# A change to a kernel

A Trainium2 kernel in raw Bass. Each change is traced through the code before it is run; then its result is given, and at the end why.

## The inputs

From the reference program:

~~~python
kernel_name = 'mk_decoder_preln_d1_seqx_r4_e64f81'
~~~

The reference program's inputs, by name, type and shape:

~~~text
x: float32 [8, 256, 512]
ctx_2048: float32 [8, 256, 512]
L0_attn_Wq: float32 [512, 512]
L0_attn_Wk: float32 [512, 128]
L0_attn_Wv: float32 [512, 128]
L0_attn_Wo: float32 [512, 512]
L0_xattn_ssm_kernel: float32 [32, 512]
L0_xattn_D: float32 [32]
L0_ffn_w_gate: float32 [2048, 512]
L0_ffn_w_up: float32 [2048, 512]
L0_ffn_w_down: float32 [512, 2048]
L0_ffn_subln_weight: float32 [2048]
~~~

## The kernel

This version passes the check below. Parts that the changes do not touch are left out, as marked.

~~~python
from contextlib import ExitStack
import concourse.bass as bass
from concourse import mybir
ALU = mybir.AluOpType
ACT = mybir.ActivationFunctionType
AX = mybir.AxisListType
BF16 = mybir.dt.bfloat16
F32 = mybir.dt.float32
I32 = mybir.dt.int32
P = 128
B, T, C = 8, 256, 512
TT = T // P
CK = C // P
HKV, G, DH = 4, 4, 32
HQ = HKV * G
NV = TT * HKV
H2, HD = 32, 8
L = C
LB = L // P
PAIRS = HD * (HD + 1) // 2
KROW = 640
FF = 2048
NT = B * TT
WCH = 12
LN_EPS, RMS_EPS, SUB_EPS, Q_EPS = 1e-5, 1.1920929e-07, 1e-6, 1e-5
RSQRT_GUESS = float(0x5F3759DF)
MAGIC = 12582912.0
def pair_at(i):
    return i * HD - i * (i - 1) // 2
class Signal:
    def __init__(self, sem, per):
        self.sem, self.per = sem, per
    def at(self, turn, n):
        return turn * self.per + n
def wait(eng, signal, turn, n):
    eng.wait_ge(signal.sem, signal.at(turn, n))
def apart(eng):
    eng.nop(nofuse=True)
def spread(ap, n):
    return ap[:, :, None].broadcast_to([ap.shape[0], ap.shape[1], n])
def attention(nc, ctx, m, x, wq, wv, wo, ssm, dskip, wall, krows):
    def sb(name, shape, dt=F32):
        return ctx.enter_context(nc.sbuf_tensor(name, shape, dt))
    def sig(name, per=1):
        return Signal(ctx.enter_context(nc.semaphore(name)), per)
# ... lines 46 to 50 left out
    xn, xt = sb("xn", [P, TT, C]), sb("xt", [P, CK, T])
# ... lines 52 to 64 left out
    S, TB, MB = m.ps[:, 0:4, :], m.ps[:, 4:6, :], m.ps[:, 6:8, :]
# ... lines 66 to 82 left out
    def _(sp):
        xv = x.rearrange("b (t p) c -> p (b t) c", p=P)
        sp.dma_start(m.x[:, 0:TT, :], xv[:, 0:TT, :]).then_inc(d_x0.sem, 16)
        sp.dma_start(wq_s[:], wq.rearrange("(k p) n -> p k n", p=P)).then_inc(d_w.sem, 16)
        sp.dma_start(wv_s[:], wv.rearrange("(k p) n -> p k n", p=P)).then_inc(d_w.sem, 16)
        sp.dma_start(m.x[:, TT:, :], xv[:, TT:, :]).then_inc(d_x.sem, 16)
        sp.dma_start(kp[:, P - 1:P - 1 + L], ssm).then_inc(d_k.sem, 16)
        sp.dma_start(dk[:], dskip.rearrange("(h o) -> h o", o=1)).then_inc(d_k.sem, 16)
        sp.dma_start(wo_s[:], wo.rearrange("(k p) n -> p k n", p=P)).then_inc(d_w.sem, 16)
        sp.wait_ge(c_kp.sem, 1)
        sp.wait_ge(c_pad.sem, 2)
        sp.dma_start(krows[:, :], kp[:]).then_inc(d_kp.sem, 16)
        for r in range(2):
            sp.dma_start(wst[:, r, :], wall[r]).then_inc(d_ws[r].sem, 16)
        with sp.Fori(2, 7) as i:
            for r in range(2):
                wait(sp, s_abs, i - 2, r + 1)
                sp.dma_start(wst[:, r, :], wall[bass.ds((i - 1) * 2 + r, 1)].rearrange("o p n -> (o p) n")
                             ).then_inc(d_ws[r].sem, 16)
        sp.wait_ge(d_kp.sem, 16)
    @block.tensor
    def _(pe):
        def a_front(i, first):
            for t in range(TT):
                wait(pe, s_xn, i, t + 1)
                if not first:
                    if isinstance(i, int) and i == 1:
                        wait(pe, s_qte, 0, 2)
                    else:
                        wait(pe, s_q2e, i - 2, t + 1)
                for k in range(CK):
                    mm = pe.transpose(TB[:, t, k * P:(k + 1) * P], xn[:, t, k * P:(k + 1) * P], m.ident[:])
                mm.then_inc(s_xt.sem, 1)
        def a_qv(i, first):
            wait(pe, s_xte, i, 2)
            if first:
                pe.wait_ge(d_w.sem, 48)
            for t in range(TT):
                for k in range(CK):
                    mm = pe.matmul(TB[:, 0, t * P:(t + 1) * P], xt[:, k, t * P:(t + 1) * P], wv_s[:, k, :],
                                   start=(k == 0), stop=(k == CK - 1))
            mm.then_inc(s_v.sem, 1)
            for t in range(TT):
                for k in range(CK):
                    mm = pe.matmul(MB[:, t, :], xt[:, k, t * P:(t + 1) * P], wq_s[:, k, :],
                                   start=(k == 0), stop=(k == CK - 1))
                mm.then_inc(s_q.sem, 1)
        def a_back(i):
            for t in range(TT):
                wait(pe, s_qn, i, t + 1)
                if t == 0:
                    wait(pe, s_vn, i, 1)
                for k in range(CK):
                    mm = pe.transpose(TB[:, t, k * P:(k + 1) * P], qn[:, t, k * P:(k + 1) * P], m.ident[:])
                mm.then_inc(s_qt.sem, 1)
            for t in range(TT):
                mm = pe.transpose(MB[:, 0, t * P:(t + 1) * P], vn[:, t, :], m.ident[:])
            mm.then_inc(s_ktp.sem, 1)
        def scores(i):
            wait(pe, s_qte, i, 2)
            wait(pe, s_kte, i, 1)
            for n in range(16):
                s, gp, kv = n // 8, n // 4 % 2, n % 4
                if n >= 2:
                    wait(pe, s_e, i, n - 1)
                pe.matmul(S[:, n % 2, :], kt[:, kv, s * P:(s + 1) * P], qt[:, 2 * gp:2 * gp + 2, :],
                          start=True, stop=True).then_inc(s_sc.sem, 1)
        def q2_transpose(i, has_next=True):
            for t in range(TT):
                wait(pe, s_xn2, i, t + 1)
                if has_next:
                    wait(pe, s_qte, i + 1, t + 1)
                else:
                    wait(pe, s_q2e, i - 1, t + 1)
                for k in range(CK):
                    mm = pe.transpose(TB[:, t, k * P:(k + 1) * P], xn2[:, t, k * P:(k + 1) * P], m.ident[:])
                mm.then_inc(s_q2t.sem, 1)
        def pv(i):
            wait(pe, s_e, i, 16)
            wait(pe, s_vo, i, 1)
            for first, sig_ in ((0, s_den), (2, s_pv)):
                for gp in range(2):
                    for s in range(TT):
                        for kv in range(HKV):
                            mm = pe.matmul(S[kv * DH:(kv + 1) * DH, first + gp, :],
                                           vo[:, s, kv * DH:(kv + 1) * DH] if first else m.ones[:, 0:DH],
                                           pt[:, s, kv, gp * C:(gp + 1) * C],
                                           start=(s == 0), stop=(s == TT - 1))
                    mm.then_inc(sig_.sem, 1)
        def project(i):
            for t in range(TT):
                wait(pe, s_y, i, 2)
                for k in range(CK):
                    mm = pe.matmul(S[:, 2 + t, :], yt[:, k, t * P:(t + 1) * P], wo_s[:, k, :],
                                   start=(k == 0), stop=(k == CK - 1))
                mm.then_inc(s_wo.sem, 1)
        def turn(i, has_prev=True, has_next=True):
            scores(i)
            if has_prev:
                q2_transpose(i - 1)
            if has_next:
                a_front(i + 1, False)
            pv(i)
            if has_next:
                a_qv(i + 1, False)
            project(i)
            if has_next:
                a_back(i + 1)
# ... lines 191 to 194 left out
        turn(0, has_prev=False)
# ... lines 196 to 200 left out
    def _(act):
        def a_front(i):
            for t in range(TT):
                wait(act, s_xt, i, t + 1)
                act.copy(xt[:, :, t * P:(t + 1) * P], TB[:, t, :].rearrange("p (k t) -> p k t", k=CK)
                         ).then_inc(s_xte.sem, 1)
            wait(act, s_v, i, 1)
            act.activation(sq[:, 0:TT * P], TB[:, 0, 0:TT * P], ACT.Square).then_inc(s_sq.sem, 1)
            act.copy(vn.rearrange("p t n -> p (t n)"), TB[:, 0, 0:TT * P]).then_inc(s_vn.sem, 1)
            for t in range(TT):
                wait(act, s_q, i, t + 1)
                act.activation(sq[:, TT * P + t * C:TT * P + (t + 1) * C], MB[:, t, :], ACT.Square
                               ).then_inc(s_sq.sem, 1)
        def a_back(i):
            wait(act, s_ktp, i, 1)
            for kv in range(HKV):
                r = slice(kv * DH, (kv + 1) * DH)
                last = act.copy(kt[r, kv, :], MB[r, 0, 0:T])
            last.then_inc(s_kte.sem, 1)
        def exponentials(i):
            for n in range(16):
                s, gp, kv = n // 8, n // 4 % 2, n % 4
                wait(act, s_sc, i, n + 1)
                c = s * HKV + kv
                act.activation(pt[:, s, kv, gp * C:(gp + 1) * C], S[:, n % 2, :],
                               ACT.Exp, scale=rqk[:, c:c + 1]).then_inc(s_e.sem, 1)
        def q2_out(i):
            for t in range(TT):
                wait(act, s_q2t, i, t + 1)
                act.copy(m.qo.rearrange("p l b n -> p l (b n)")[:, :, bass.ds(i * T + t * P, P)],
                         TB[:, t, :].rearrange("p (k t) -> p k t", k=CK)).then_inc(s_q2e.sem, 1)
        def project(i, has_prev):
            for t in range(TT):
                wait(act, s_wo, i, t + 1)
                if t == 0 and has_prev:
                    wait(act, s_sso, i - 1, 2)
                elif t == 1:
                    wait(act, s_sso, i, 1)
                act.activation(osq[:], S[:, 2 + t, :], ACT.Square, accum_out=sso[:, t:t + 1]
                               ).then_inc(s_sso.sem, 1)
        def weight_sums(i):
            for r in range(2):
                act.wait_ge(d_ws[r].sem, i * 16)
                act.activation(wst[:, r, :], wst[:, r, :], ACT.Abs,
                               accum_out=m.wabs[:, bass.ds((i - 1) * 2 + r, 1)]).then_inc(s_abs.sem, 1)
        def turn(i, has_prev=True, has_next=True, middle=False):
            exponentials(i)
            if has_prev:
                q2_out(i - 1)
            if has_next:
                a_front(i + 1)
            project(i, has_prev)
            if has_next:
                a_back(i + 1)
            if middle:
                weight_sums(i)
# ... lines 257 to 259 left out
        turn(0, has_prev=False)
# ... lines 261 to 265 left out
    def _(dve):
        def row(i, t):
            return m.x[:, bass.ds(i * TT + t, 1), :].rearrange("p o c -> p (o c)")
        def layer_norm_stats(i, stats, mv, ve, bn, agg, var):
            apart(dve)
            for t in range(TT):
                nc.vector.bn_stats(stats[:, t, :], row(i, t)).then_inc(bn.sem, 1)
            for t in range(TT):
                wait(dve, bn, i, t + 1)
                apart(dve)
                nc.vector.bn_aggr(mv[:, t, :], stats[:, t, :]).then_inc(agg.sem, 1)
            wait(dve, agg, i, 2)
            nc.vector.tensor_scalar(ve[:], mv[:, :, 1], LN_EPS, None, ALU.add).then_inc(var.sem, 1)
        def a_front(i):
            layer_norm_stats(i, stats, mv, ve1, s_bn1, s_mv1, s_ve1)
            wait(dve, s_rs1, i, 1)
            for t in range(TT):
                nc.vector.tensor_scalar(xn[:, t, :], row(i, t), mv[:, t, 0:1], rs1[:, t:t + 1],
                                        ALU.subtract, ALU.mult).then_inc(s_xn.sem, 1)
        def a_mid(i, first=False):
            for part, (lo, hi) in enumerate(((0, NV + HQ), (NV + HQ, NV + 2 * HQ))):
                v, n, r = ve2[:, lo:hi], nt[:, lo:hi], rqk[:, lo:hi]
                wait(dve, s_sq, i, part + 2)
                nc.vector.tensor_reduce(ssq[:, lo:hi], sq[:, lo * DH:hi * DH].rearrange("p (n d) -> p n d", d=DH),
                                        AX.X, ALU.add).then_inc(s_ssq.sem, 1)
                wait(dve, s_ssq, i, part + 1)
                nc.vector.tensor_scalar(v, ssq[:, lo:hi], 1.0 / DH, RMS_EPS, ALU.mult, ALU.add
# ... lines 293 to 302 left out
                for k in range(3):
# ... lines 304 to 307 left out
                    wait(dve, s_nr, i, at + 3 * k + 4)
                    nc.vector.scalar_tensor_tensor(r, n, 1.5, r, ALU.add, ALU.mult).then_inc(s_nr.sem, 1)
                wait(dve, s_nr, i, at + 11)
                nc.vector.tensor_tensor(qn[:, part, :].rearrange("p (h d) -> p h d", d=DH),
# ... lines 312 to 314 left out
        def a_back(i):
            for t in range(TT):
                wait(dve, s_qt, i, t + 1)
                nc.vector.tensor_copy(qt[:, :, t * P:(t + 1) * P], TB[:, t, :].rearrange("p (k t) -> p k t", k=CK)
                                      ).then_inc(s_qte.sem, 1)
        def head_norm(i, first):
            for gp in range(2):
                wait(dve, s_den, i, gp + 1)
                if gp == 0 and not first:
                    wait(dve, s_y, i - 1, 2)
                nc.vector.reciprocal(rden[:, gp * C:(gp + 1) * C], S[:, gp, :]).then_inc(s_rd.sem, 1)
            for gp in range(2):
                wait(dve, s_pv, i, gp + 1)
                wait(dve, s_rd, i, gp + 1)
                nc.vector.tensor_tensor(yt[:, 2 * gp:2 * gp + 2, :].rearrange("p g t -> p (g t)"), S[:, 2 + gp, :],
                                        rden[:, gp * C:(gp + 1) * C], ALU.mult).then_inc(s_y.sem, 1)
        def residual(i):
            wait(dve, s_sso, i, 2)
            nc.vector.tensor_scalar(ve3[:], sso[:], 1.0 / C, RMS_EPS, ALU.mult, ALU.add).then_inc(s_ve3.sem, 1)
            wait(dve, s_ro, i, 1)
            for t in range(TT):
                nc.vector.scalar_tensor_tensor(row(i, t), S[:, 2 + t, :], ro[:, t:t + 1], row(i, t),
                                               ALU.mult, ALU.add).then_inc(s_x1.sem, 1)
            wait(dve, s_x1, i, 2)
            layer_norm_stats(i, stats2, mv2, ve4, s_bn2, s_mv2, s_ve4)
            wait(dve, s_rs4, i, 1)
            for t in range(TT):
                nc.vector.tensor_scalar(xn2[:, t, :], row(i, t), mv2[:, t, 0:1], rs4[:, t:t + 1],
                                        ALU.subtract, ALU.mult).then_inc(s_xn2.sem, 1)
        def turn(i, has_next=True, first=False):
            if has_next:
                a_front(i + 1)
            head_norm(i, first)
            if has_next:
                a_mid(i + 1)
                a_back(i + 1)
            residual(i)
        nc.vector.memset(half[:], -0.5).then_inc(c_half.sem, 1)
        nc.vector.memset(m.ones[:], 1.0).then_inc(c_ones.sem, 1)
        nc.vector.memset(kt[:], 0.0).then_inc(c_kt.sem, 1)
        nc.vector.memset(m.magic[:, 0:1], MAGIC).then_inc(c_ones.sem, 1)
        nc.vector.memset(m.magic[:, 1:2], -MAGIC).then_inc(c_ones.sem, 1)
        nc.vector.memset(kp[:, 0:P - 1], 0.0).then_inc(c_pad.sem, 1)
        nc.vector.memset(kp[:, P - 1 + L:KROW], 0.0).then_inc(c_pad.sem, 1)
        dve.wait_ge(d_x0.sem, 16)
        a_front(0)
        dve.wait_ge(d_k.sem, 32)
        nc.vector.tensor_tensor(kp[:, P - 1:P], kp[:, P - 1:P], dk[:], ALU.add).then_inc(c_kp.sem, 1)
        a_mid(0, first=True)
        a_back(0)
        dve.wait_ge(d_x.sem, 16)
        turn(0, first=True)
# ... lines 367 to 370 left out
    def _(pool):
        def power(out, var, signal_in, signal_out, i):
            wait(pool, signal_in, i, 1)
            nc.gpsimd.tensor_tensor(out[:], var[:], half[:, 0:var.shape[1]], ALU.pow).then_inc(signal_out.sem, 1)
        def a(i, first=False):
            power(rs1, ve1, s_ve1, s_rs1, i)
            wait(pool, s_vn, i, 1)
            if not first:
                wait(pool, s_pv, i - 1, 2)
            apart(pool)
            nc.gpsimd.tensor_copy(vo[:], vn[:]).then_inc(s_vo.sem, 1)
        def b(i):
            power(ro, ve3, s_ve3, s_ro, i)
            power(rs4, ve4, s_ve4, s_rs4, i)
        nc.gpsimd.memset(m.ident[:], 0.0).then_inc(c_ident.sem, 1)
        pool.wait_ge(c_ident.sem, 1)
        nc.gpsimd.affine_select(out=m.ident[:], in_=m.ident[:], compare_op=ALU.not_equal, fill=1.0, base=0,
                                pattern=[[-1, P]], channel_multiplier=1).then_inc(c_ident.sem, 1)
        pool.wait_ge(c_half.sem, 1)
        a(0, first=True)
        a(1)
        b(0)
        with pool.Fori(1, B - 1) as i:
            a(i + 1)
            b(i)
        b(B - 1)
def convolve(nc, ctx, m, ctxt, wall, krows):
    def sb(name, shape, dt=F32):
        return ctx.enter_context(nc.sbuf_tensor(name, shape, dt))
    def sig(name, per=1):
        return Signal(ctx.enter_context(nc.semaphore(name)), per)
    NB = LB * B
# ... lines 403 to 414 left out
    PR = H2 // 2
    block = ctx.enter_context(nc.Block())
    @block.sync
    def _(sp):
        sp.dma_start(m.big.rearrange("p (l n) -> p l n", l=LB), ctxt.rearrange("l p b n -> p l (b n)")
                     ).then_inc(d_c.sem, 16)
        def load_toeplitz(h, r):
            src = bass.AP(krows.tensor, h * KROW, [[1, P], [1, L]])
            sp.dma_start(toep[r][:], src).then_inc(d_t[r].sem, 16)
        def load_weights(n, r):
            sp.dma_start(m.wst[:, r, :], wall[bass.ds(n, 1)].rearrange("o p n -> (o p) n")
                         ).then_inc(d_wc[r].sem, 16)
        for r in range(2):
            load_toeplitz(r, r)
            load_weights(r, r)
        with sp.Fori(1, PR) as i:
            for r in range(2):
                sp.wait_ge(s_conv.sem, 2 * i + r - 1)
                load_toeplitz(2 * i + r, r)
    @block.gpsimd
    def _(pool):
        def products(h, r):
            for i in range(HD):
                n = HD - i
                out = kv[r].rearrange("p l (b s) -> p (l b) s", s=PAIRS)[:, :, pair_at(i):pair_at(i) + n]
                last = nc.gpsimd.tensor_tensor(out, c[:, :, bass.ds(h * HD + i, n)],
                                               c[:, :, bass.ds(h * HD + i, 1)].broadcast_to([P, NB, n]), ALU.mult)
            last.then_inc(s_kv.sem, 1)
        pool.wait_ge(d_c.sem, 16)
        for r in range(2):
            products(r, r)
        with pool.Fori(1, PR) as i:
            for r in range(2):
                pool.wait_ge(s_conv.sem, 2 * i + r - 1)
                products(2 * i + r, r)
    @block.tensor
    def _(pe):
        pe.wait_ge(c_sum.sem, 1)
        pe.matmul(m.ps[:, 0, 0:3], m.ones[:], wsum[:], start=True, stop=True).then_inc(c_tot.sem, 1)
        def conv(h, r, first):
            pe.wait_ge(d_t[r].sem, (h // 2 + 1) * 16 if first else (h + 1) * 16)
            pe.wait_ge(s_kv.sem, (h + 1) if first else 2 * h + r + 1)
            for lb in range(LB):
                for d in range(lb + 1):
                    mm = pe.matmul(m.ps[:, 4 * r + lb, 0:B * PAIRS], toep[r][:, d * P:(d + 1) * P],
                                   kv[r][:, lb - d, :], start=(d == 0), stop=(d == lb))
            mm.then_inc(s_conv.sem, 1)
        pe.wait_ge(c_mean.sem, 1)
        conv(0, 0, True)
        conv(1, 1, True)
        with pe.Fori(1, PR) as i:
            for r in range(2):
                pe.wait_ge(s_ys.sem, 2 * i + r - 1)
                conv(i, r, False)
    @block.scalar
    def _(act):
        def empty(r, conv_count):
            act.wait_ge(s_conv.sem, conv_count)
            act.copy(ys[r][:], m.ps[:, 4 * r:4 * r + 4, 0:B * PAIRS]).then_inc(s_ys.sem, 1)
        def round_chunk(n, r):
            act.activation(m.wst[:, r, :], m.wst[:, r, :], ACT.Identity, bias=m.magic[:, 0:1],
                           scale=m.wscale[:, bass.ds(n, 1)]).then_inc(s_rnd.sem, 1)
        def sign_chunk(n, r):
            act.activation(m.wt[:, bass.ds(n, 1), :].rearrange("p o n -> p (o n)"), m.wst[:, r, :], ACT.Sign,
                           bias=m.magic[:, 1:2]).then_inc(s_tern.sem, 1)
        act.wait_ge(c_scale.sem, 2)
        for r in range(2):
            act.wait_ge(d_wc[r].sem, 16)
            empty(r, r + 1)
            round_chunk(r, r)
            act.wait_ge(s_rnd.sem, r + 1)
            sign_chunk(r, r)
        with act.Fori(1, 6) as i:
            for r in range(2):
                act.wait_ge(s_tern.sem, 2 * i + r - 1)
                act.dma_start(m.wst[:, r, :], wall[bass.ds(2 * i + r, 1)].rearrange("o p n -> (o p) n")
                              ).then_inc(d_wc[r].sem, 16)
            for r in range(2):
                act.wait_ge(s_red.sem, 2 * i + r - 1)
                empty(r, 2 * i + r + 1)
                act.wait_ge(d_wc[r].sem, (i + 1) * 16)
                round_chunk(2 * i + r, r)
                act.wait_ge(s_rnd.sem, 2 * i + r + 1)
                sign_chunk(2 * i + r, r)
        with act.Fori(6, PR) as i:
            for r in range(2):
                act.wait_ge(s_red.sem, 2 * i + r - 1)
                empty(r, 2 * i + r + 1)
    @block.vector
    def _(dve):
        nc.vector.tensor_reduce(wsum[:], m.wabs.rearrange("p (w k) -> p w k", w=3), AX.X, ALU.add
                                ).then_inc(c_sum.sem, 1)
        dve.wait_ge(c_tot.sem, 1)
        nc.vector.tensor_scalar(m.wmean[:], m.ps[:, 0, 0:3], 1.0 / (FF * C), Q_EPS, ALU.mult, ALU.max
                                ).then_inc(c_mean.sem, 1)
        dve.wait_ge(c_mean.sem, 1)
        nc.vector.reciprocal(wsum[:], m.wmean[:]).then_inc(c_scale.sem, 1)
        dve.wait_ge(c_scale.sem, 1)
        nc.vector.tensor_copy(m.wscale.rearrange("p (w k) -> p w k", w=3), spread(wsum[:], 4)
                              ).then_inc(c_scale.sem, 1)
        def contract(h, r, count, first):
            q = qo[:, :, bass.ds(h * HD, HD)]
            y = ys[r].rearrange("p l (b s) -> p (l b) s", s=PAIRS)
            dve.wait_ge(s_ys.sem, count)
            for i in range(HD):
                n, at = HD - i, pair_at(i)
                last = nc.vector.tensor_tensor(z[r][:, :, i:HD, i], y[:, :, at:at + n],
                                        qo[:, :, bass.ds(h * HD + i, 1)].broadcast_to([P, NB, n]), ALU.mult)
                if i < HD - 1:
                    last = nc.vector.tensor_tensor(z[r][:, :, i, i + 1:HD], y[:, :, at + 1:at + n],
                                            qo[:, :, bass.ds(h * HD + i + 1, n - 1)], ALU.mult)
            last.then_inc(s_z.sem, 1)
            dve.wait_ge(s_z.sem, count)
            apart(dve)
            nc.vector.tensor_reduce(q, z[r][:], AX.X, ALU.add).then_inc(s_red.sem, 1)
        contract(0, 0, 1, True)
        contract(1, 1, 2, True)
        with dve.Fori(1, PR) as i:
            for r in range(2):
                dve.wait_ge(s_red.sem, 2 * i + r - 1)
                contract(2 * i + r, r, 2 * i + r + 1, False)
def ffn(nc, ctx, m, g, out):
    def sb(name, shape, dt=F32):
        return ctx.enter_context(nc.sbuf_tensor(name, shape, dt))
    def two(name, shape, dt=F32):
        return [sb(f"{name}{r}", shape, dt) for r in range(2)]
    def sig(name, per=1):
        return Signal(ctx.enter_context(nc.semaphore("f_" + name)), per)
    IC = FF // C
    FK = FF // P
    gate_w, up_w = m.wt[:, 0:4, :], m.wt[:, 4:8, :]
    down_w = m.wt[:, 8:12, :].rearrange("p a (b n) -> p (a b) n", n=C)
    qo = m.qo.rearrange("p l b n -> p l (b n)")
    gb = sb("gb", [P, FF])
    identb = sb("identb", [P, P], BF16)
    half, w3 = sb("fhalf", [P, 1]), sb("w3", [P, 1])
    conv_part = sb("conv_part", [P, LB, P])
    st, mv, ve, rs = sb("st", [P, 6]), sb("mv3", [P, 2]), sb("ve", [P, 1]), sb("rs", [P, 1])
    xn, xq32, xq = sb("xn3", [P, C]), sb("xq32", [P, C]), sb("xq", [P, C], BF16)
    mx, cl, rc, s127, cx, cx2 = (sb(n, [P, 1]) for n in ("mx", "cl", "rc", "s127", "cx", "cx2"))
    cf = two("cf", [P, 1])
    xqt = sb("xqt", [P, CK, P], BF16)
    rl, r2, a = two("rl", [P, C]), two("r2", [P, C]), two("a", [P, C])
    asq, ss = sb("asq", [P, C]), sb("ss", [P, IC])
    act_w = [m.big[:, 0:FF], m.big[:, FF:2 * FF]]
    act32 = m.big[:, 2 * FF:3 * FF]
    act8, act8t = two("act8", [P, FF], BF16), sb("act8t", [P, FK, P], BF16)
    cc, sm, var, r4, cr, mb, bm, rb, rbc, qs = (sb(n, [P, 1]) for n in (
        "cc", "sm", "var", "r4", "cr", "mb", "bm", "rb", "rbc", "qs"))
    fd = two("fd", [P, 1])
    ot = two("ot", [P, C])
    GB, UB, TB, NB, DB = m.ps[:, 0:2, :], m.ps[:, 2:4, :], m.ps[:, 4, :], m.ps[:, 5:7, :], m.ps[:, 7, :]
    tbb = TB.bitcast(BF16)
    nbb = NB.rearrange("p a b -> p (a b)").bitcast(BF16)
    d_g, c_ident, c_half, c_w3 = (sig(n) for n in ("g_in", "ident", "half", "w3"))
    s_place, s_turned, s_x2, s_bn, s_mv, s_ve, s_rs, s_xn = (sig(n) for n in (
        "place", "turned", "x2", "bn", "mv", "ve", "rs", "xn"))
    s_mx, s_cl, s_rc, s_s127, s_cx, s_cx2, s_cf = (sig(n) for n in ("mx", "cl", "rc", "s127", "cx", "cx2", "cf"))
    s_x32, s_xq, s_xqt, s_xqe = (sig(n) for n in ("x32", "xq", "xqt", "xqe"))
    s_g, s_u, s_rl, s_r2, s_a, s_as, s_w = (sig(n, IC) for n in ("g", "u", "rl", "r2", "a", "as", "w"))
    s_sm, s_cc, s_var, s_r4, s_mb, s_cr, s_bm, s_rb, s_rbc, s_qs, s_fd = (sig(n) for n in (
        "sm", "cc", "var", "r4", "mb", "cr", "bm", "rb", "rbc", "qs", "fd"))
    s_a32, s_a8, s_a8t, s_dn, s_fin, s_a8e = (sig(n) for n in ("a32", "a8", "a8t", "dn", "fin", "a8e"))
    s_a8e.per = 2
    d_o = [sig("d_o0"), sig("d_o1")]
    block = ctx.enter_context(nc.Block())
    outv = out.rearrange("b (t p) c -> (b t) p c", p=P)
    def schedule(turn, fori):
        turn(0, 0, after=False, last=False)
        turn(1, 1, last=False)
        turn(2, 0, stored=False)
        turn(3, 1, stored=False)
        with fori(2, NT // 2 - 1) as i:
            for r in range(2):
                turn(2 * i + r, r, pair=i)
        turn(NT - 2, 0, pair=NT // 2 - 1)
        turn(NT - 1, 1, pair=NT // 2 - 1, rows=False)
    @block.sync
    def _(sp):
        sp.dma_start(gb[:], g.rearrange("(o n) -> o n", o=1).broadcast_to([P, FF])).then_inc(d_g.sem, 16)
        with sp.Fori(0, NT // 2) as i:
            for r in range(2):
                wait(sp, s_fin, 2 * i + r, 1)
                sp.dma_start(outv[bass.ds(2 * i + r, 1)].rearrange("o p c -> (o p) c"), ot[r][:]
                             ).then_inc(d_o[r].sem, 16)
        for r in range(2):
            sp.wait_ge(d_o[r].sem, 16 * NT // 2)
    @block.tensor
    def _(pe):
        def turn_conv_part(t, first=False):
            wait(pe, s_place, t, 1)
            if not first:
                wait(pe, s_xqe, t - 1, 1)
            for k in range(LB):
                mm = pe.transpose(TB[:, k * P:(k + 1) * P], conv_part[:, k, :], m.ident[:])
            mm.then_inc(s_turned.sem, 1)
        def turn_rows(t):
            wait(pe, s_xq, t, 1)
            for k in range(CK):
                mm = pe.transpose(tbb[:, k * P:(k + 1) * P], xq[:, k * P:(k + 1) * P], identb[:])
            mm.then_inc(s_xqt.sem, 1)
        def turn_act(t, r, first=False):
            wait(pe, s_a8, t, 1)
            if not first:
                wait(pe, s_a8e, t - 1, 2)
            for k in range(FK):
                mm = pe.transpose(nbb[:, k * P:(k + 1) * P], act8[r][:, k * P:(k + 1) * P], identb[:])
            mm.then_inc(s_a8t.sem, 1)
        def down(t, first=False):
            if not first:
                wait(pe, s_fin, t - 1, 1)
            for k in range(FK):
                if k % (FK // 2) == 0:
                    wait(pe, s_a8e, t, k // (FK // 2) + 1)
                mm = pe.matmul(DB, act8t[:, k, :], down_w[:, k, :], start=(k == 0), stop=(k == FK - 1))
            mm.then_inc(s_dn.sem, 1)
        def turn(t, r, after=True, last=True, rows=True, stored=True, pair=None):
            wait(pe, s_xqe, t, 1)
            for n in range(IC):
                if n >= 2:
                    wait(pe, s_a, t, n - 1)
                elif after:
                    wait(pe, s_a, t - 1, n + 3)
                for bank, wt, s in ((GB, gate_w, s_g), (UB, up_w, s_u)):
                    for k in range(CK):
                        mm = pe.matmul(bank[:, n % 2, :], xqt[:, k, :], wt[:, k, n * C:(n + 1) * C],
                                       start=(k == 0), stop=(k == CK - 1))
                    mm.then_inc(s.sem, 1)
                if n == 0 and rows:
                    turn_conv_part(t + 1)
            if last:
                turn_act(t - 2, r, first=not stored and r == 0)
            if rows:
                turn_rows(t + 1)
            if last:
                down(t - 2, first=not stored and r == 0)
        pe.wait_ge(c_ident.sem, 2)
        turn_conv_part(0, first=True)
        turn_rows(0)
        schedule(turn, pe.Fori)
        for t in (NT - 2, NT - 1):
            turn_act(t, t % 2)
            down(t)
    @block.scalar
    def _(act):
        def relu(t, n):
            wait(act, s_g, t, n + 1)
            act.activation(rl[n % 2][:], GB[:, n % 2, :], ACT.Relu).then_inc(s_rl.sem, 1)
            wait(act, s_rl, t, n + 1)
            act.activation(r2[n % 2][:], rl[n % 2][:], ACT.Square).then_inc(s_r2.sem, 1)
        def square(t, n, after=True):
            wait(act, s_a, t, n + 1)
            if n >= 1:
                wait(act, s_as, t, n)
            elif after:
                wait(act, s_as, t - 1, IC)
                wait(act, s_sm, t - 1, 1)
            act.activation(asq[:], a[n % 2][:], ACT.Square, accum_out=ss[:, n:n + 1]).then_inc(s_as.sem, 1)
        def rows_out(t):
            wait(act, s_xqt, t, 1)
            act.copy(xqt.rearrange("p k t -> p (k t)"), tbb[:, 0:C]).then_inc(s_xqe.sem, 1)
        def quantise(t, r):
            wait(act, s_qs, t, 1)
            act.activation(act32, act_w[r], ACT.Identity, bias=m.magic[:, 0:1], scale=qs[:]).then_inc(s_a32.sem, 1)
        def turn(t, r, after=True, last=True, rows=True, stored=True, pair=None):
            relu(t, 0)
            relu(t, 1)
            square(t, 0, after)
            relu(t, 2)
            square(t, 1)
            if after:
                quantise(t - 1, 1 - r)
            relu(t, 3)
            square(t, 2)
            square(t, 3)
            if rows:
                rows_out(t + 1)
        rows_out(0)
        schedule(turn, act.Fori)
        quantise(NT - 1, 1)
    @block.vector
    def _(dve):
        def row(t):
            return m.x[:, bass.ds(t, 1), :].rearrange("p o c -> p (o c)")
        def rows_a(t):
            wait(dve, s_turned, t, 1)
            nc.vector.tensor_tensor(row(t), TB, row(t), ALU.add).then_inc(s_x2.sem, 1)
            wait(dve, s_x2, t, 1)
            apart(dve)
            nc.vector.bn_stats(st[:], row(t)).then_inc(s_bn.sem, 1)
            wait(dve, s_bn, t, 1)
            apart(dve)
            nc.vector.bn_aggr(mv[:], st[:]).then_inc(s_mv.sem, 1)
            wait(dve, s_mv, t, 1)
            nc.vector.tensor_scalar(ve[:], mv[:, 1:2], LN_EPS, None, ALU.add).then_inc(s_ve.sem, 1)
        def rows_b(t):
            wait(dve, s_rs, t, 1)
            nc.vector.tensor_scalar(xn[:], row(t), mv[:, 0:1], rs[:], ALU.subtract, ALU.mult).then_inc(s_xn.sem, 1)
            wait(dve, s_xn, t, 1)
            nc.vector.tensor_reduce(mx[:], xn[:], AX.X, ALU.max, apply_absolute_value=True).then_inc(s_mx.sem, 1)
            wait(dve, s_mx, t, 1)
            nc.vector.tensor_scalar(cl[:], mx[:], Q_EPS, None, ALU.max).then_inc(s_cl.sem, 1)
            wait(dve, s_cl, t, 1)
            nc.vector.reciprocal(rc[:], cl[:]).then_inc(s_rc.sem, 1)
            nc.vector.tensor_scalar(cx[:], cl[:], 1.0 / 127.0, None, ALU.mult).then_inc(s_cx.sem, 1)
            wait(dve, s_rc, t, 1)
            nc.vector.tensor_scalar(s127[:], rc[:], 127.0, None, ALU.mult).then_inc(s_s127.sem, 1)
            wait(dve, s_cx, t, 1)
            nc.vector.tensor_scalar(cx2[:], cx[:], cx[:], w3[:], ALU.mult, ALU.mult).then_inc(s_cx2.sem, 1)
        def rows_c(t, r):
            wait(dve, s_s127, t, 1)
            nc.vector.tensor_scalar(xq32[:], xn[:], s127[:], MAGIC, ALU.mult, ALU.add).then_inc(s_x32.sem, 1)
            wait(dve, s_cx2, t, 1)
            nc.vector.tensor_scalar(cf[r][:], cx2[:], cx[:], None, ALU.mult).then_inc(s_cf.sem, 1)
            wait(dve, s_x32, t, 1)
            nc.vector.tensor_scalar(xq[:], xq32[:], -MAGIC, None, ALU.add).then_inc(s_xq.sem, 1)
        def chunk(t, n, after=True):
            wait(dve, s_r2, t, n + 1)
            wait(dve, s_u, t, n + 1)
            if n >= 2 or after:
                tp, np_ = (t, n - 1) if n >= 2 else (t - 1, n - 1 + IC)
                wait(dve, s_as, tp, np_)
                wait(dve, s_w, tp, np_)
            nc.vector.tensor_tensor(a[n % 2][:], UB[:, n % 2, :], r2[n % 2][:], ALU.mult).then_inc(s_a.sem, 1)
        def scale_a(t, r):
            wait(dve, s_as, t, IC)
            nc.vector.tensor_reduce(sm[:], ss[:], AX.X, ALU.add).then_inc(s_sm.sem, 1)
            nc.vector.tensor_scalar(cc[:], cf[r][:], cf[r][:], 1.0 / FF, ALU.mult, ALU.mult).then_inc(s_cc.sem, 1)
            wait(dve, s_cc, t, 1)
            wait(dve, s_sm, t, 1)
            nc.vector.tensor_scalar(var[:], sm[:], cc[:], SUB_EPS, ALU.mult, ALU.add).then_inc(s_var.sem, 1)
            wait(dve, s_w, t, IC)
            nc.vector.tensor_reduce(mb[:], act_w[r], AX.X, ALU.max, apply_absolute_value=True).then_inc(s_mb.sem, 1)
        def scale_b(t, r):
            wait(dve, s_r4, t, 1)
            nc.vector.tensor_scalar(cr[:], r4[:], cf[r][:], None, ALU.mult).then_inc(s_cr.sem, 1)
            wait(dve, s_mb, t, 1)
            wait(dve, s_cr, t, 1)
            nc.vector.tensor_scalar(bm[:], mb[:], cr[:], Q_EPS, ALU.mult, ALU.max).then_inc(s_bm.sem, 1)
            wait(dve, s_bm, t, 1)
            nc.vector.reciprocal(rb[:], bm[:]).then_inc(s_rb.sem, 1)
            wait(dve, s_rb, t, 1)
            nc.vector.tensor_scalar(qs[:], rb[:], cr[:], 127.0, ALU.mult, ALU.mult).then_inc(s_qs.sem, 1)
            nc.vector.tensor_scalar(fd[r][:], bm[:], m.wmean[:, 2:3], 1.0 / 127.0, ALU.mult, ALU.mult
                                    ).then_inc(s_fd.sem, 1)
        def act_out(t):
            wait(dve, s_a8t, t, 1)
            for h in range(2):
                nc.vector.tensor_copy(act8t[:, 8 * h:8 * h + 8, :].rearrange("p k t -> p (k t)"),
                                      nbb[:, 1024 * h:1024 * h + 1024]).then_inc(s_a8e.sem, 1)
        def final(t, r, stores):
            wait(dve, s_dn, t, 1)
            wait(dve, s_fd, t, 1)
            if stores is not None:
                dve.wait_ge(d_o[r].sem, stores * 16)
            nc.vector.scalar_tensor_tensor(ot[r][:], DB, fd[r][:], row(t), ALU.mult, ALU.add).then_inc(s_fin.sem, 1)
        def turn(t, r, after=True, last=True, rows=True, stored=True, pair=None):
            chunk(t, 0, after)
            if after:
                scale_a(t - 1, 1 - r)
            chunk(t, 1, after)
            if after:
                scale_b(t - 1, 1 - r)
            if rows:
                rows_a(t + 1)
            chunk(t, 2)
            if rows:
                rows_b(t + 1)
                rows_c(t + 1, 1 - r)
            chunk(t, 3)
            if last:
                act_out(t - 2)
                final(t - 2, r, pair - 1 if stored else None)
        nc.vector.memset(half[:], -0.5).then_inc(c_half.sem, 1)
        nc.vector.tensor_scalar(w3[:], m.wmean[:, 0:1], m.wmean[:, 0:1], m.wmean[:, 1:2], ALU.mult, ALU.mult
                                ).then_inc(c_w3.sem, 1)
        dve.wait_ge(c_w3.sem, 1)
        rows_a(0)
        rows_b(0)
        rows_c(0, 0)
        schedule(turn, dve.Fori)
        scale_a(NT - 1, 1)
        scale_b(NT - 1, 1)
        for t in (NT - 2, NT - 1):
            act_out(t)
            final(t, t % 2, NT // 2 - 1)
    @block.gpsimd
    def _(pool):
        def place(t, first=False):
            if not first:
                wait(pool, s_turned, t - 1, 1)
            apart(pool)
            nc.gpsimd.tensor_copy(conv_part[:], qo[:, :, bass.ds(t * P, P)]).then_inc(s_place.sem, 1)
        def power(out, var, ready, done, t):
            wait(pool, ready, t, 1)
            nc.gpsimd.tensor_tensor(out[:], var[:], half[:], ALU.pow).then_inc(done.sem, 1)
        def weigh(t, n, r):
            wait(pool, s_a, t, n + 1)
            nc.gpsimd.tensor_tensor(act_w[r][:, n * C:(n + 1) * C], a[n % 2][:], gb[:, n * C:(n + 1) * C], ALU.mult
                                    ).then_inc(s_w.sem, 1)
        def integers(t, r):
            wait(pool, s_a32, t, 1)
            apart(pool)
            nc.gpsimd.tensor_scalar(act8[r][:], act32, 1.0, -MAGIC, ALU.mult, ALU.add).then_inc(s_a8.sem, 1)
        def turn(t, r, after=True, last=True, rows=True, stored=True, pair=None):
            place_next = not (isinstance(t, int) and t == NT - 2)
            weigh(t, 0, r)
            if after:
                power(r4, var, s_var, s_r4, t - 1)
            weigh(t, 1, r)
            if rows:
                power(rs, ve, s_ve, s_rs, t + 1)
            weigh(t, 2, r)
            if after:
                integers(t - 1, 1 - r)
            if rows and place_next:
                place(t + 2)
            weigh(t, 3, r)
        nc.gpsimd.memset(identb[:], 0.0).then_inc(c_ident.sem, 1)
        pool.wait_ge(c_ident.sem, 1)
        nc.gpsimd.affine_select(out=identb[:], in_=identb[:], compare_op=ALU.not_equal, fill=1.0, base=0,
                                pattern=[[-1, P]], channel_multiplier=1).then_inc(c_ident.sem, 1)
        pool.wait_ge(c_half.sem, 1)
        pool.wait_ge(d_g.sem, 16)
        place(0, first=True)
        power(rs, ve, s_ve, s_rs, 0)
        place(1)
        schedule(turn, pool.Fori)
        power(r4, var, s_var, s_r4, NT - 1)
        integers(NT - 1, 1)
class Memory:
    pass
def decoder_layer(nc, x, ctxt, wq, wv, wo, ssm, dskip, wall, g, out):
    krows = nc.dram_tensor("krows", (H2, KROW), F32, kind="Internal").ap()
    with ExitStack() as ctx:
        def sb(name, shape, dt=F32):
            return ctx.enter_context(nc.sbuf_tensor(name, shape, dt))
        m = Memory()
        m.x = sb("x_all", [P, NT, C])
        m.qo = sb("qo", [P, LB, B, T])
        m.big = sb("big", [P, 8192])[:]
# ... lines 856 to 858 left out
        m.ps = ctx.enter_context(nc.psum_tensor("ps", [P, 8, 512], F32))
        with ExitStack() as outer:
            m.wst = outer.enter_context(nc.sbuf_tensor("wst", [P, 2, FF], F32))
            with ExitStack() as stage:
                attention(nc, stage, m, x, wq, wv, wo, ssm, dskip, wall, krows)
        m.wt = sb("wt", [P, WCH, FF], BF16)
        with ExitStack() as stage:
            m.wst = stage.enter_context(nc.sbuf_tensor("wst2", [P, 2, FF], F32))
            convolve(nc, stage, m, ctxt, wall, krows)
        with ExitStack() as stage:
            ffn(nc, stage, m, g, out)
def kernel(**inputs):
    import numpy as np
    import concourse.bacc as bacc
    from concourse.bass_utils import run_bass_kernel_spmd
    f = {k: np.ascontiguousarray(v) for k, v in inputs.items()}
# ... lines 875 to 877 left out
    wall = np.concatenate([
        f["L0_ffn_w_gate"].T.reshape(4, P, FF), f["L0_ffn_w_up"].T.reshape(4, P, FF),
        f["L0_ffn_w_down"].T.reshape(4, 4, P, C).transpose(0, 2, 1, 3).reshape(4, P, FF)])
    arrays = {"x": f["x"], "ctxt": ctxt, "wq": wq, "wv": f["L0_attn_Wv"], "wo": wo,
              "ssm": f["L0_xattn_ssm_kernel"], "dskip": f["L0_xattn_D"], "wall": wall,
              "g": f["L0_ffn_subln_weight"]}
    arrays = {k: np.ascontiguousarray(v) for k, v in arrays.items()}
    nc = bacc.Bacc("TRN2", target_bir_lowering=False, num_devices=1)
    aps = [nc.dram_tensor(f"in_{k}", v.shape, mybir.dt.from_np(v.dtype), kind="ExternalInput").ap()
           for k, v in arrays.items()]
    out = nc.dram_tensor("out_y", (B, T, C), F32, kind="ExternalOutput").ap()
# ... lines 889 to 892 left out
~~~

## The check

Each version is built for the chip and then run in the instruction-level simulator with its race detector on. The run must end, and the outputs must be finite and agree with the reference within bounds. A version can fail by a data race, a semaphore race, a deadlock, NaN or inf, wrong values, a read of memory that it has not written, or a refusal by the build. The simulator fills memory that was never written with NaN and refuses most reads of bytes that still belong to an earlier tile.

## Change 1, to the kernel above

~~~diff
--- before.py
+++ after.py
@@ -550,17 +550,18 @@
     half, w3 = sb("fhalf", [P, 1]), sb("w3", [P, 1])
     conv_part = sb("conv_part", [P, LB, P])
     st, mv, ve, rs = sb("st", [P, 6]), sb("mv3", [P, 2]), sb("ve", [P, 1]), sb("rs", [P, 1])
-    xn, xq32, xq = sb("xn3", [P, C]), sb("xq32", [P, C]), sb("xq", [P, C], BF16)
+    xn, xq32, xq = sb("xn3", [P, C]), sb("xq32", [P, C]), two("xq", [P, C], BF16)
     mx, cl, rc, s127, cx, cx2 = (sb(n, [P, 1]) for n in ("mx", "cl", "rc", "s127", "cx", "cx2"))
-    cf = two("cf", [P, 1])
-    xqt = sb("xqt", [P, CK, P], BF16)
+    cf_all = sb("cf_all", [P, NT])
+    xqt = two("xqt", [P, CK, P], BF16)
     rl, r2, a = two("rl", [P, C]), two("r2", [P, C]), two("a", [P, C])
     asq, ss = sb("asq", [P, C]), sb("ss", [P, IC])
     act_w = [m.big[:, 0:FF], m.big[:, FF:2 * FF]]
     act32 = m.big[:, 2 * FF:3 * FF]
     act8, act8t = two("act8", [P, FF], BF16), sb("act8t", [P, FK, P], BF16)
-    cc, sm, var, r4, cr, mb, bm, rb, rbc, qs = (sb(n, [P, 1]) for n in (
-        "cc", "sm", "var", "r4", "cr", "mb", "bm", "rb", "rbc", "qs"))
+    mb4 = sb("mb4", [P, IC])
+    cc, sm, var, r4, cr, mb, bm, rb, qs = (sb(n, [P, 1]) for n in (
+        "cc", "sm", "var", "r4", "cr", "mb", "bm", "rb", "qs"))
     fd = two("fd", [P, 1])
     ot = two("ot", [P, C])
     GB, UB, TB, NB, DB = m.ps[:, 0:2, :], m.ps[:, 2:4, :], m.ps[:, 4, :], m.ps[:, 5:7, :], m.ps[:, 7, :]
@@ -571,9 +572,9 @@
         "place", "turned", "x2", "bn", "mv", "ve", "rs", "xn"))
     s_mx, s_cl, s_rc, s_s127, s_cx, s_cx2, s_cf = (sig(n) for n in ("mx", "cl", "rc", "s127", "cx", "cx2", "cf"))
     s_x32, s_xq, s_xqt, s_xqe = (sig(n) for n in ("x32", "xq", "xqt", "xqe"))
-    s_g, s_u, s_rl, s_r2, s_a, s_as, s_w = (sig(n, IC) for n in ("g", "u", "rl", "r2", "a", "as", "w"))
-    s_sm, s_cc, s_var, s_r4, s_mb, s_cr, s_bm, s_rb, s_rbc, s_qs, s_fd = (sig(n) for n in (
-        "sm", "cc", "var", "r4", "mb", "cr", "bm", "rb", "rbc", "qs", "fd"))
+    s_g, s_u, s_rl, s_r2, s_a, s_as, s_w, s_mb4 = (sig(n, IC) for n in ("g", "u", "rl", "r2", "a", "as", "w", "mb4"))
+    s_sm, s_cc, s_var, s_r4, s_mb, s_cr, s_bm, s_rb, s_qs, s_fd = (sig(n) for n in (
+        "sm", "cc", "var", "r4", "mb", "cr", "bm", "rb", "qs", "fd"))
     s_a32, s_a8, s_a8t, s_dn, s_fin, s_a8e = (sig(n) for n in ("a32", "a8", "a8t", "dn", "fin", "a8e"))
     s_a8e.per = 2
     d_o = [sig("d_o0"), sig("d_o1")]
@@ -587,8 +588,8 @@
         with fori(2, NT // 2 - 1) as i:
             for r in range(2):
                 turn(2 * i + r, r, pair=i)
-        turn(NT - 2, 0, pair=NT // 2 - 1)
-        turn(NT - 1, 1, pair=NT // 2 - 1, rows=False)
+        turn(NT - 2, 0, pair=NT // 2 - 1, rows=False)
+        turn(NT - 1, 1, pair=NT // 2 - 1, rows=False, more=False)
     @block.sync
     def _(sp):
         sp.dma_start(gb[:], g.rearrange("(o n) -> o n", o=1).broadcast_to([P, FF])).then_inc(d_g.sem, 16)
@@ -608,10 +609,12 @@
             for k in range(LB):
                 mm = pe.transpose(TB[:, k * P:(k + 1) * P], conv_part[:, k, :], m.ident[:])
             mm.then_inc(s_turned.sem, 1)
-        def turn_rows(t):
+        def turn_rows(t, r, behind=True):
             wait(pe, s_xq, t, 1)
+            if behind:
+                wait(pe, s_x2, t + 1, 1)
             for k in range(CK):
-                mm = pe.transpose(tbb[:, k * P:(k + 1) * P], xq[:, k * P:(k + 1) * P], identb[:])
+                mm = pe.transpose(tbb[:, k * P:(k + 1) * P], xq[r][:, k * P:(k + 1) * P], identb[:])
             mm.then_inc(s_xqt.sem, 1)
         def turn_act(t, r, first=False):
             wait(pe, s_a8, t, 1)
@@ -628,7 +631,7 @@
                     wait(pe, s_a8e, t, k // (FK // 2) + 1)
                 mm = pe.matmul(DB, act8t[:, k, :], down_w[:, k, :], start=(k == 0), stop=(k == FK - 1))
             mm.then_inc(s_dn.sem, 1)
-        def turn(t, r, after=True, last=True, rows=True, stored=True, pair=None):
+        def turn(t, r, after=True, last=True, rows=True, more=True, stored=True, pair=None):
             wait(pe, s_xqe, t, 1)
             for n in range(IC):
                 if n >= 2:
@@ -637,20 +640,21 @@
                     wait(pe, s_a, t - 1, n + 3)
                 for bank, wt, s in ((GB, gate_w, s_g), (UB, up_w, s_u)):
                     for k in range(CK):
-                        mm = pe.matmul(bank[:, n % 2, :], xqt[:, k, :], wt[:, k, n * C:(n + 1) * C],
+                        mm = pe.matmul(bank[:, n % 2, :], xqt[r][:, k, :], wt[:, k, n * C:(n + 1) * C],
                                        start=(k == 0), stop=(k == CK - 1))
                     mm.then_inc(s.sem, 1)
                 if n == 0 and rows:
-                    turn_conv_part(t + 1)
-            if last:
-                turn_act(t - 2, r, first=not stored and r == 0)
-            if rows:
-                turn_rows(t + 1)
+                    turn_conv_part(t + 2)
+                if n == 2 and more:
+                    turn_rows(t + 1, 1 - r, behind=rows)
+                if n == 2 and last:
+                    turn_act(t - 2, r, first=not stored and r == 0)
             if last:
                 down(t - 2, first=not stored and r == 0)
         pe.wait_ge(c_ident.sem, 2)
         turn_conv_part(0, first=True)
-        turn_rows(0)
+        turn_rows(0, 0, behind=False)
+        turn_conv_part(1)
         schedule(turn, pe.Fori)
         for t in (NT - 2, NT - 1):
             turn_act(t, t % 2)
@@ -670,13 +674,13 @@
                 wait(act, s_as, t - 1, IC)
                 wait(act, s_sm, t - 1, 1)
             act.activation(asq[:], a[n % 2][:], ACT.Square, accum_out=ss[:, n:n + 1]).then_inc(s_as.sem, 1)
-        def rows_out(t):
+        def rows_out(t, r):
             wait(act, s_xqt, t, 1)
-            act.copy(xqt.rearrange("p k t -> p (k t)"), tbb[:, 0:C]).then_inc(s_xqe.sem, 1)
+            act.copy(xqt[r].rearrange("p k t -> p (k t)"), tbb[:, 0:C]).then_inc(s_xqe.sem, 1)
         def quantise(t, r):
             wait(act, s_qs, t, 1)
             act.activation(act32, act_w[r], ACT.Identity, bias=m.magic[:, 0:1], scale=qs[:]).then_inc(s_a32.sem, 1)
-        def turn(t, r, after=True, last=True, rows=True, stored=True, pair=None):
+        def turn(t, r, after=True, last=True, rows=True, more=True, stored=True, pair=None):
             relu(t, 0)
             relu(t, 1)
             square(t, 0, after)
@@ -684,12 +688,12 @@
             square(t, 1)
             if after:
                 quantise(t - 1, 1 - r)
+            if more:
+                rows_out(t + 1, 1 - r)
             relu(t, 3)
             square(t, 2)
             square(t, 3)
-            if rows:
-                rows_out(t + 1)
-        rows_out(0)
+        rows_out(0, 0)
         schedule(turn, act.Fori)
         quantise(NT - 1, 1)
     @block.vector
@@ -725,9 +729,9 @@
             wait(dve, s_s127, t, 1)
             nc.vector.tensor_scalar(xq32[:], xn[:], s127[:], MAGIC, ALU.mult, ALU.add).then_inc(s_x32.sem, 1)
             wait(dve, s_cx2, t, 1)
-            nc.vector.tensor_scalar(cf[r][:], cx2[:], cx[:], None, ALU.mult).then_inc(s_cf.sem, 1)
+            nc.vector.tensor_scalar(cf_all[:, bass.ds(t, 1)], cx2[:], cx[:], None, ALU.mult).then_inc(s_cf.sem, 1)
             wait(dve, s_x32, t, 1)
-            nc.vector.tensor_scalar(xq[:], xq32[:], -MAGIC, None, ALU.add).then_inc(s_xq.sem, 1)
+            nc.vector.tensor_scalar(xq[r][:], xq32[:], -MAGIC, None, ALU.add).then_inc(s_xq.sem, 1)
         def chunk(t, n, after=True):
             wait(dve, s_r2, t, n + 1)
             wait(dve, s_u, t, n + 1)
@@ -736,18 +740,24 @@
                 wait(dve, s_as, tp, np_)
                 wait(dve, s_w, tp, np_)
             nc.vector.tensor_tensor(a[n % 2][:], UB[:, n % 2, :], r2[n % 2][:], ALU.mult).then_inc(s_a.sem, 1)
-        def scale_a(t, r):
+        def greatest(t, n, r):
+            wait(dve, s_w, t, n + 1)
+            nc.vector.tensor_reduce(mb4[:, n:n + 1], act_w[r][:, n * C:(n + 1) * C], AX.X, ALU.max,
+                                    apply_absolute_value=True).then_inc(s_mb4.sem, 1)
+        def scale(t, r):
+            cf = cf_all[:, bass.ds(t, 1)]
             wait(dve, s_as, t, IC)
             nc.vector.tensor_reduce(sm[:], ss[:], AX.X, ALU.add).then_inc(s_sm.sem, 1)
-            nc.vector.tensor_scalar(cc[:], cf[r][:], cf[r][:], 1.0 / FF, ALU.mult, ALU.mult).then_inc(s_cc.sem, 1)
+            nc.vector.tensor_scalar(cc[:], cf, cf, 1.0 / FF, ALU.mult, ALU.mult).then_inc(s_cc.sem, 1)
             wait(dve, s_cc, t, 1)
             wait(dve, s_sm, t, 1)
             nc.vector.tensor_scalar(var[:], sm[:], cc[:], SUB_EPS, ALU.mult, ALU.add).then_inc(s_var.sem, 1)
-            wait(dve, s_w, t, IC)
-            nc.vector.tensor_reduce(mb[:], act_w[r], AX.X, ALU.max, apply_absolute_value=True).then_inc(s_mb.sem, 1)
+            wait(dve, s_mb4, t, IC)
+            nc.vector.tensor_reduce(mb[:], mb4[:], AX.X, ALU.max).then_inc(s_mb.sem, 1)
         def scale_b(t, r):
+            cf = cf_all[:, bass.ds(t, 1)]
             wait(dve, s_r4, t, 1)
-            nc.vector.tensor_scalar(cr[:], r4[:], cf[r][:], None, ALU.mult).then_inc(s_cr.sem, 1)
+            nc.vector.tensor_scalar(cr[:], r4[:], cf, None, ALU.mult).then_inc(s_cr.sem, 1)
             wait(dve, s_mb, t, 1)
             wait(dve, s_cr, t, 1)
             nc.vector.tensor_scalar(bm[:], mb[:], cr[:], Q_EPS, ALU.mult, ALU.max).then_inc(s_bm.sem, 1)
@@ -768,22 +778,28 @@
             if stores is not None:
                 dve.wait_ge(d_o[r].sem, stores * 16)
             nc.vector.scalar_tensor_tensor(ot[r][:], DB, fd[r][:], row(t), ALU.mult, ALU.add).then_inc(s_fin.sem, 1)
-        def turn(t, r, after=True, last=True, rows=True, stored=True, pair=None):
+        def turn(t, r, after=True, last=True, rows=True, more=True, stored=True, pair=None):
             chunk(t, 0, after)
             if after:
-                scale_a(t - 1, 1 - r)
+                greatest(t - 1, 3, 1 - r)
+                scale(t - 1, 1 - r)
             chunk(t, 1, after)
             if after:
                 scale_b(t - 1, 1 - r)
+            greatest(t, 0, r)
             if rows:
-                rows_a(t + 1)
+                rows_a(t + 2)
             chunk(t, 2)
+            greatest(t, 1, r)
             if rows:
-                rows_b(t + 1)
-                rows_c(t + 1, 1 - r)
-            chunk(t, 3)
+                rows_b(t + 2)
             if last:
                 act_out(t - 2)
+            chunk(t, 3)
+            greatest(t, 2, r)
+            if rows:
+                rows_c(t + 2, r)
+            if last:
                 final(t - 2, r, pair - 1 if stored else None)
         nc.vector.memset(half[:], -0.5).then_inc(c_half.sem, 1)
         nc.vector.tensor_scalar(w3[:], m.wmean[:, 0:1], m.wmean[:, 0:1], m.wmean[:, 1:2], ALU.mult, ALU.mult
@@ -792,8 +808,12 @@
         rows_a(0)
         rows_b(0)
         rows_c(0, 0)
+        rows_a(1)
+        rows_b(1)
+        rows_c(1, 1)
         schedule(turn, dve.Fori)
-        scale_a(NT - 1, 1)
+        greatest(NT - 1, 3, 1)
+        scale(NT - 1, 1)
         scale_b(NT - 1, 1)
         for t in (NT - 2, NT - 1):
             act_out(t)
@@ -816,19 +836,18 @@
             wait(pool, s_a32, t, 1)
             apart(pool)
             nc.gpsimd.tensor_scalar(act8[r][:], act32, 1.0, -MAGIC, ALU.mult, ALU.add).then_inc(s_a8.sem, 1)
-        def turn(t, r, after=True, last=True, rows=True, stored=True, pair=None):
-            place_next = not (isinstance(t, int) and t == NT - 2)
+        def turn(t, r, after=True, last=True, rows=True, more=True, stored=True, pair=None):
+            if rows:
+                place(t + 2)
             weigh(t, 0, r)
             if after:
                 power(r4, var, s_var, s_r4, t - 1)
             weigh(t, 1, r)
             if rows:
-                power(rs, ve, s_ve, s_rs, t + 1)
+                power(rs, ve, s_ve, s_rs, t + 2)
             weigh(t, 2, r)
             if after:
                 integers(t - 1, 1 - r)
-            if rows and place_next:
-                place(t + 2)
             weigh(t, 3, r)
         nc.gpsimd.memset(identb[:], 0.0).then_inc(c_ident.sem, 1)
         pool.wait_ge(c_ident.sem, 1)
@@ -839,6 +858,7 @@
         place(0, first=True)
         power(rs, ve, s_ve, s_rs, 0)
         place(1)
+        power(rs, ve, s_ve, s_rs, 1)
         schedule(turn, pool.Fori)
         power(r4, var, s_var, s_r4, NT - 1)
         integers(NT - 1, 1)
~~~

### Trace

1. Hunks in order.
 - Buffers: `xq` and `xqt` become pairs, `cf` becomes `cf_all` [P, NT], `mb4` [P, 4] is new, `rbc` goes.
 - Semaphores: `s_mb4` (per 4) added, `s_rbc` removed.
 - `schedule`: turn 14 gets `rows=False`; turn 15 also gets `more=False`.
 - PE `turn_rows(t, r, behind)`: new wait on `s_x2` of t + 1; reads `xq[r]`, writes bank 4 through `tbb`.
 - PE `turn`: reads `xqt[r]`; `turn_conv_part(t + 2)` after n = 0; `turn_rows(t + 1)` and `turn_act` after n = 2; prologue gains `turn_conv_part(1)`.
 - ACT: `rows_out(t, r)` writes `xqt[r]`, moved before `relu(t, 3)`.
 - DVE: `cf_all` column writes and reads; `greatest` per chunk; `scale` replaces `scale_a`; rows run two turns ahead; prologue handles rows 0 and 1.
 - Pool: `place(t + 2)` first in the turn, `power(rs, ...)` for t + 2, prologue `power` for 1.

2. Space and names. `xq` grows by 1 KiB per partition and `xqt` by 1 KiB; `cf_all` and `mb4` are 64 and 16 bytes. The large ffn residents are `x_all` 32, `qo` 32, `big` 32 and `wt` 48 KiB, plus about 48 KiB of stage buffers, near 193 KiB with small tiles. The Trainium skill's SBUF page gives about 208 KiB usable on trn2, so this is not within 5 KiB. The number of semaphores is unchanged, one in and one out. Every `turn` takes `more`, so the keyword is accepted on all four engines. No printed line still uses `rbc` or the old `cf` list.

3. Operands. `cf_all[:, bass.ds(t, 1)]` is a [P, 1] fp32 slice in SBUF, used as output, input and pointer scalar on the Vector engine. Both uses in `cc` start at partition 0, so no quadrant mismatch arises. `mb4[:, n:n + 1]` is an ordinary reduce output. The transpose of bf16 `xq[r]` into `tbb` keeps its dtype and unit step.

4. Prologue on bank 4 (`TB`), in PE order: conv 0, rows 0, conv 1.
 - conv 0 needs `s_place` >= 1; DVE `rows_a(0)` reads `TB` and sets `s_x2` to 1.
 - `turn_rows(0, 0, behind=False)` waits `s_xq` >= 1, which DVE posts after that read. It posts `s_xqt` = 1.
 - ACT `rows_out(0, 0)` waits `s_xqt` >= 1, copies into `xqt[0]` and posts `s_xqe` = 1.
 - `turn_conv_part(1)` waits `s_place` >= 2 and `wait(pe, s_xqe, t - 1, 1)`, that is at(0, 1) = 1. Both arrive: `place(1)` needs `s_turned` >= 1, which conv 0 posted. conv 1 posts `s_turned` = 2.
 - DVE then runs rows 1: `rows_a(1)` waits `s_turned` >= 2, posts `s_x2` = 2 and `s_ve` = 2; the new Pool `power(rs, ve, s_ve, s_rs, 1)` answers. `rows_c(1, 1)` writes `xq[1]` and posts `s_xq` = 2.
 Does `power` for row 1 overwrite `rs` before `rows_b(0)` read it? `s_ve` = 2 comes after DVE passed its wait on `s_xn` >= 1, so that read had ended. The prologue completes.

5. PE turn 0. `wait(pe, s_xqe, t, 1)` needs 1 and passes. For n = 0, `after=False` skips the `s_a` wait; gate and up matmuls run from `xqt[0]`, posting `s_g` = 1 and `s_u` = 1. Then `if n == 0 and rows: turn_conv_part(t + 2)` calls `turn_conv_part(2)`. Which values must it see?
 - `wait(pe, s_place, t, 1)` with t = 2 needs `s_place` >= 3. Pool turn 0 begins with `place(2)`, which waits `s_turned` >= 2, already posted by conv 1. This arrives.
 - `if not first: wait(pe, s_xqe, t - 1, 1)` with t = 2 is at(1, 1) = 2, so `s_xqe` >= 2.

6. Is that second wait really unchanged? The hunk around it starts at old line 608 and new line 609, at `for k in range(LB):`. The previous hunk also ends with an offset of +1, so nothing between them, the two waits included, was altered. `s_xqe` has per = 1; only `s_a8e.per` is set to 2.

7. Who brings `s_xqe` from 1 to 2? The only increment is in `rows_out`. Its second call is ACT turn 0, `if more: rows_out(t + 1, 1 - r)`, which starts with `wait(act, s_xqt, t, 1)` for row 1, needing `s_xqt` >= 2. The only increment of `s_xqt` is in `turn_rows`. The prologue called it once, for row 0. The second call is `turn_rows(t + 1, 1 - r, behind=rows)` under `if n == 2 and more:` in the same PE turn 0, after the blocked `turn_conv_part(2)`. The PE stream is issued in order past a semaphore wait; the skill's TensorE page allows only weight loads to be pulled ahead within the engine queue, and matmuls keep program order. A transpose that itself sits behind this wait in the program cannot run first.

8. Could another path release it? ACT itself stops earlier: `relu(0, 0)` passes on `s_g` >= 1, then `relu(0, 1)` waits `s_g` >= 2, which PE posts only for n = 1. DVE finishes `chunk(0, 0)` and stops at `chunk(0, 1)` on `s_u` >= 2. Pool does `place(2)` and `weigh(0, 0, 0)`, then waits `s_a` >= 2. All four compute engines wait, with PE at `s_xqe` >= 2 holding the others. SP waits for `s_fin`.

9. The reversal also shows in `behind`: `turn_rows(1, ...)` waits `s_x2` for row 2, value 3, which needs `rows_a(2)` and hence conv 2. So conv 2 must precede rows 1, while conv 2's own wait demands that rows 1 have been copied out. The cycle closes from either side, and it would repeat in every turn with rows.

10. Remaining places, briefly. `mb4` columns 0 to 2 are written in turn t and column 3 in turn t + 1 by `greatest(t - 1, 3, 1 - r)`, ahead of `scale`, which waits `s_mb4` for all four; columns 0 to 2 of the next turn come after that reduce, behind `scale_b`'s wait on `s_mb`. `act_w[r]` chunks are read behind matching `s_w` counts. `cf_all` has a column per row, so running two ahead overwrites nothing. `xq[r]` for row t + 2 is rewritten in turn t, after `xqt[r]` for row t was consumed. None of these is met before step 7.

11. Does anything fail before PE reaches that wait? The bank 4 accesses of the prologue are ordered by the chain in step 4, and `place(2)` overwrites `conv_part` only after `s_turned` >= 2. The n = 0 matmuls in banks 0 and 2 touch nothing that the prologue leaves open. `convolve` and `decoder_layer` are partly left out, but the diff does not touch them.

12. The forecast is a hang in the ffn stage during turn 0. It is certain on every schedule: `turn_conv_part(2)` needs `s_xqe` >= 2, and that count hangs on `turn_rows(1, ...)`, later on the same PE queue.

Verdict before the run: it deadlocks (chance of passing: 2 in 100).

### Result

The version deadlocked.

~~~text
DeadlockException: Deadlock detected!
simulate(): machine quiescent with 50 timeline(s) still parked — deadlock:
  core 0 I-1955: parked on SemWait { wait: SyncWait { sync_type: semaphore, id: 190, ant_name: Some("f_xqe"), wait_mode: sem_ge_imm, wait_value: Some(2), wait_reg: None }, receive_overhead_ns: 29 }
  core 0 I-1973: parked on DeviceAcqu
~~~

## Trying a fix

Steps 5 to 7 found it: I-1955, parked on f_xqe >= 2, is the wait in turn_conv_part(2), ahead of turn_rows(1) on the PE queue. Conversion 2 actually needs row 0 copied out and DVE's row 1 read finished. The cut I-1973 line decides nothing.

~~~diff
--- before.py
+++ after.py
@@ -606,5 +606,5 @@
             wait(pe, s_place, t, 1)
             if not first:
-                wait(pe, s_xqe, t - 1, 1)
+                wait(pe, s_x2, t - 1, 1)
             for k in range(LB):
                 mm = pe.transpose(TB[:, k * P:(k + 1) * P], conv_part[:, k, :], m.ident[:])
@@ -655,4 +655,5 @@
         turn_conv_part(0, first=True)
         turn_rows(0, 0, behind=False)
+        wait(pe, s_xqe, 0, 1)
         turn_conv_part(1)
         schedule(turn, pe.Fori)
~~~

The prologue keeps f_xqe >= 1 before conv 1, and each turn's first wait already protects the ACT copy before conv t + 2. The new s_x2 wait protects conv 1's bank 4 data from conv 2; rows_a(1) supplies its count without later PE work. No space or semaphore is added. The remaining risk is a second fault in the reordered quantising and row stages, but their waits traced through appear closed. Chance of passing: 88 in 100.

The patched version passed the check.

The pass confirms the two waits together; neither was run alone, nor was the patched version run on a chip. The patch cures the fault and keeps the change: rows still run two turns ahead. The added waits follow real reads of `TB`, so no more order than needed is imposed, and no overlap that the bank allows is given up. The printed code shows no other place to mend.

## Why change 1 failed

An awaited count must not hang on work behind the wait in the same queue. This rule comes from the code; the Trainium skill's hang page lists unsatisfiable semaphore waits as a cause. Before the change, the wait at the head of each turn had already met the helper's count. A chip would hang too (not run).

The trace in hindsight. The forecast was right. Step 7 decided it, after step 5 worked out the count.

Step 8 is false in one detail: "stops at `chunk(0, 1)` on `s_u` >= 2". `chunk` waits `s_r2` first, and since `relu(0, 1)` is blocked on `s_g` >= 2, `s_r2` stands at 1; the vector queue stops on `s_r2` >= 2. The cycle is unaffected.

The patched version's pass clears the space estimate of step 2, the operands of step 3 and, in the simulator, the `mb4`, `cf_all` and `xq` accesses of step 10. The last sentence of step 10 is too broad: `rows_c(0, 0)` and `rows_c(1, 1)` already write `cf_all` and both `xq` buffers in the prologue. No second fault was named. The deciding steps 5 to 7 rest on printed lines; the space estimate of step 2 could not count what lines 856 to 858 allocate.

To carry over. When a pipeline is made to run one row further ahead, recompute the counts in the helper waits that the diff leaves alone, and check that each awaited increment does not depend on work later in the same queue.
